# A change to a kernel

A Trainium2 kernel in raw Bass. Each change is traced through the code before it is run; then its result is given, and at the end why.

## The inputs

From the reference program:

~~~python
kernel_name = 'mk_xattn_ffn_d1_seqx_r8_d8a6bd'
~~~

The reference program's inputs, by name, type and shape:

~~~text
x: float32 [4, 512, 128]
ctx_1024: float32 [4, 154, 128]
mask_SxS2_ik0: int32 [512, 154]
L0_xattn_Wq: float32 [128, 128]
L0_xattn_bq: float32 [128]
L0_xattn_Wk: float32 [128, 128]
L0_xattn_bk: float32 [128]
L0_xattn_Wv: float32 [128, 128]
L0_xattn_bv: float32 [128]
L0_xattn_Wo: float32 [128, 128]
L0_xattn_bo: float32 [128]
L0_ffn_Wg: float32 [128, 16]
L0_ffn_W1: float32 [16, 128, 256]
L0_ffn_b1: float32 [16, 256]
L0_ffn_W11: float32 [16, 128, 256]
L0_ffn_b11: float32 [16, 256]
L0_ffn_W2: float32 [16, 256, 128]
L0_ffn_b2: float32 [16, 128]
L0_ffn_Ws1: float32 [128, 512]
L0_ffn_bs1: float32 [512]
L0_ffn_Ws11: float32 [128, 512]
L0_ffn_bs11: float32 [512]
L0_ffn_Ws2: float32 [512, 128]
L0_ffn_bs2: float32 [128]
~~~

## The kernel

This version passes the check below. Parts that the changes do not touch are left out, as marked.

~~~python
from contextlib import ExitStack
import concourse.bass as bass
from concourse import mybir
ALU = mybir.AluOpType
ACT = mybir.ActivationFunctionType
AX = mybir.AxisListType
F32 = mybir.dt.float32
F32R = mybir.dt.float32r
BF16 = mybir.dt.bfloat16
I32 = mybir.dt.int32
U32 = mybir.dt.uint32
P = 128
B, S, D = 4, 512, 128
# ... lines 14 to 18 left out
NE, H = 16, 256
NX = 18
NT = B * S // P
QT = S // P
TOK = B * S
# ... lines 24 to 26 left out
TILES = 2 * TOK // P + NE
SLOTS = TILES * P
RUN = TILES - 1
SETTLED = NE + 2 * (TOK - S) // P
PIECES = tuple((QT * c, QT) for c in range(B - 1)) + ((NT - QT, QT // 2), (NT - QT // 2, QT // 2))
GROUPS = (0, 4, 5, 1, 6, 7, 2, 8, 9, 3, 10, 11)
FILL = 8
XW = D + 2
# ... lines 35 to 53 left out
V_END = 16
CW = SKP + P
WE = 2 * H + 2 * D
WB = 2 * H + 4
WU = WB + D
RP = 5
RW = 8
# ... lines 61 to 66 stand in the diff
    def then(self, ins):
        self.k += 1
        ins.then_inc(self.sem, 1)
        self.eng.wait_ge(self.sem, self.i * self.per + (self.base + self.k))
    def enter(self, i, per, first):
        self.base, self.i, self.per, self.k = self.base + self.k - first * per, i, per, 0
    def leave(self, end):
        assert self.k == self.per, (self.k, self.per)
        self.base, self.i, self.per, self.k = self.base + end * self.per, 0, 0, 0
def reach(eng, sem, i, per, k):
    if isinstance(i, int) and i * per + k <= 0:
        return
    eng.wait_ge(sem, i * per + k)
# ... lines 80 to 85 left out
def build(nc, x, ctx_t, wq, wk, wv, wo, mask_q, mask_k, bias_cols, bv_rows, bo_rows, bs_rows, wg,
          w_shared, w_up, w_down, consts, out):
    stack = ExitStack()
    with stack:
# ... lines 90 to 93 left out
        slot_dram = nc.dram_tensor("slot_rows", (SLOTS, XW), F32, kind="Internal").ap()
        result_dram = nc.dram_tensor("result_rows", (SLOTS + 2 * TOK, D), F32, kind="Internal").ap()
# ... lines 96 to 98 left out
        xs = sb("xs", [P, NT, D])
        x_hi, x_lo = sb("x_hi", [P, TOK], F32R), sb("x_lo", [P, TOK], F32R)
# ... lines 101 to 115 left out
        on_t = sb("on_t", [P, S])
# ... lines 117 to 119 left out
        bsr = sb("bsr", [P, D])
        wg_s, wg_hl = sb("wg_s", [P, NE]), sb("wg_hl", [P, 2 * NE], F32R)
        w_raw = sb("w_raw", [P, 2, WE])
        up_b, one_b = sb("up_b", [P, P], BF16), sb("one_b", [P, P], BF16)
        w = sb("w", [P, 2, 2, 2 * H], F32R)
        wd = sb("wd", [P, NE, 2 * D])
        wr = sb("wr", [P, NE, WU])
        y_b = sb("y_b", [P, 2, D])
# ... lines 128 to 130 left out
        bor = sa("bor", [P, D])
        wo_s, bvr, ctx_s = sa("wo_s", [P, D]), sa("bvr", [P, D]), sa("ctx_s", [P, B, CW])
        identb = sa("identb", [P, P], BF16)
        mq_b, mk_b = sa("mq_b", [P, QT, SKM], BF16), sa("mk_b", [P, S], BF16)
        wq_hi, wq_lo = sa("wq_hi", [P, NG * P], F32R), sa("wq_lo", [P, NG * P], F32R)
        wk_hi, wk_lo = sa("wk_hi", [P, NG * P], F32R), sa("wk_lo", [P, NG * P], F32R)
        wv_hi, wv_lo = sa("wv_hi", [P, D], F32R), sa("wv_lo", [P, D], F32R)
# ... lines 138 to 144 left out
        v_all = sa("v_all", [P, 2, D])
        q_part, qs = sa("q_part", [P, 2, S], F32R), sa("qs", [P, NG, S], F32R)
# ... lines 147 to 149 left out
        wq_raw, wk_raw, wv_raw = ss("wq_raw", [P, NG * P]), ss("wk_raw", [P, NG * P]), ss("wv_raw", [P, D])
        mq_raw, mk_raw = ss("mq_raw", [P, QT, SK], I32), ss("mk_raw", [P, S], I32)
        setup.close()
        pf = sa("pf", [P, RP, S])
        o_s = sa("o_s", [P, S])
        rinv = sa("rinv", [P, QT, HG])
        on = sa("on", [P, QT, D])
# ... lines 157 to 162 left out
        e_s, e_h = sb("e_s", [P, 2, H]), sb("e_h", [P, RH, H])
        yo = sb("yo", [P, RO, D])
        xo = sb("xo", [P, NT, 2, D])
        f_s, f_h = sb("f_s", [P, 2, S]), sb("f_h", [P, RF, S])
        ps = stack.enter_context(nc.psum_tensor("ps", [P, 8, 512], F32))
        Q_, M_, KS_, ST_, O_, T_ = 0, 1, 2, 4, 6, 7
        AB_, SUM_ = 2, (0, 6)
# ... lines 170 to 175 stand in the diff
         q_part_done, qs_done, smax_mm, max_done, mt_mm, qmax_done, st_mm, exp_done, pv_mm, os_done, ot_mm,
         on_done, ont_mm, ont_done, x1_mm, x1_done, w_split, lg_done, ex_in, ex_done, copied, sel_done,
         rank_mm, rank_read, slots_done, sent, tile_known, te_summed, te_mm, a_mm, b_mm, silu_done, h_done, w2_mm,
         x2_done, tx_mm, xgt_done, meta_done, gate_mm, lin_mm, esilu_done, eh_done,
         ey_mm, yo_done, out_done, stored, ld_wk, ld_wq, ld_xr, ld_cr, ld_wr, pool_cleared, bias_done, wlo_done, scaled, routing_set, wk_split, biased, w_kept, y_summed, ld_d, ln_eps, half_set, kl_picked, bo_added, q_half, qs_half, mpad_done, q_first) = (sem(n) for n in (
            "ld_x ld_c ld_w ld_m ld_ctx ld_b zeroed dve_step cleared scanned "
            "consts_done whi_done ln_var ln_std ln_step normed turned_mm turned_hi turned_lo lgt_mm "
# ... lines 183 to 185 left out
            "w_split lg_done ex_in ex_done copied sel_done rank_mm rank_read slots_done sent tile_known te_summed te_mm a_mm b_mm "
            "silu_done h_done w2_mm x2_done tx_mm xgt_done meta_done "
            "gate_mm lin_mm esilu_done eh_done ey_mm yo_done out_done stored ld_wk ld_wq ld_xr ld_cr ld_wr pool_cleared bias_done wlo_done scaled routing_set wk_split biased w_kept y_summed ld_d ln_eps half_set kl_picked bo_added q_half qs_half mpad_done q_first").split())
# ... lines 189 to 191 left out
        ld_r = [sem(f"ld_r{i}") for i in range(len(PIECES))]
# ... lines 193 to 199 left out
        def _(sp):
            sp.dma_start(xs[:, 0:QT, :], x[:, 0:QT, :]).then_inc(ld_x, 16)
# ... lines 202 to 210 left out
            sp.dma_start(xs[:, QT:NT, :], x[:, QT:NT, :]).then_inc(ld_xr, 16)
# ... lines 212 to 214 left out
            for e in range(2):
                sp.dma_start(w_raw[:, e, :], w_shared[e, :, :]).then_inc(ld_f[e], 16)
# ... lines 217 to 222 left out
            rows = slot_dram.rearrange("(g j p) n -> g p j n", p=P, j=4)
            def load_rows(g):
# ... lines 225 to 227 left out
                sp.dma_start(xg[:, g % 2, :, :], rows[GROUPS[g]]).then_inc(ld_g[g % 2], 16)
            ring = [n for n in range(RUN) if block_of(n) >= NE]
            def load_weights(d):
                n = block_of(ring[d])
                e = sp.value_load(te[0:1, n:n + 1], min_val=0, max_val=NE - 1)
                if d >= RW:
                    sp.wait_ge(yo_done, ring[d - RW] + 1)
# ... lines 235 to 249 left out
            for n in range(RUN):
# ... lines 251 to 256 left out
            def load_results(i):
                t, count = PIECES[i]
                sp.dma_start(xo[:, t:t + count, :, :], pairs[:, t:t + count, :, :]).then_inc(ld_r[i], 16)
# ... lines 260 to 263 left out
            for r in range(RO):
                sp.wait_ge(returned[r], (RUN - r + RO - 1) // RO * 16)
            for i in range(B - 1, len(PIECES)):
                load_results(i)
            for i, (t, count) in enumerate(PIECES):
                sp.wait_ge(out_done, i + 1)
                sp.dma_start(out[:, t:t + count, :], xs[:, t:t + count, :]).then_inc(stored, 16)
            sp.wait_ge(zeroed, 16)
            sp.wait_ge(stored, 16 * len(PIECES))
        @block.vector
        def _(dve):
            chain = Chain(dve, dve_step)
            link = chain.then
            def statistics(tiles, rows):
                for t, row in zip(tiles, rows):
                    last = dve.bn_stats(bn[:, t, :], row)
                return last
            def block_statistics(c):
                tiles = range(QT * c, QT * c + QT)
                link(statistics(tiles, (xs[:, t, :] for t in tiles)))
# ... lines 284 to 286 left out
            def scales(cols):
                dve.wait_ge(ln_std, 2)
                dve.scalar_tensor_tensor(out=nmr[:, cols], in0=mv[:, cols, 0], scalar=-1.0, in1=rstd[:, cols],
                                         op0=ALU.mult, op1=ALU.mult).then_inc(scaled, 1)
            def norm_block(c):
                dve.wait_ge(ln_std, 1)
                for t in range(QT):
                    last = dve.tensor_scalar(xn_b[:, t, :], xs[:, t, :], mv[:, t, 0:1], rstd[:, t:t + 1],
# ... lines 295 to 298 left out
            def batch_statistics(b, nb):
                reach(dve, x1_done, b, 1, nb + 1)
                statistics(range(QT), (batch_rows(b, nb, q) for q in range(QT))).then_inc(ln_step, 1)
                reach(dve, ln_step, b, 1, nb + 1)
                for q in range(QT):
                    last = dve.bn_aggr(mv[:, q, :], bn[:, q, :])
                last.then_inc(ln_var, 1)
            def batch_norm(b, nb):
                reach(dve, ln_std, b, 1, nb + 3)
                reach(dve, turned_lo, b, 1, nb)
                reach(dve, copied, b, 1, nb)
                for q in range(QT):
                    last = dve.tensor_scalar(xn_b[:, q, :], batch_rows(b, nb, q), mv[:, q, 0:1], rstd[:, q:q + 1],
                                             ALU.subtract, ALU.mult)
                last.then_inc(normed, 1)
            def batch_low(b, nb):
                reach(dve, turned_hi, b, 1, nb + 1)
                tok = bass.ds((b + nb) * S, S)
                dve.tensor_tensor(x_lo[:, tok], ps[:, T_, :], x_hi[:, tok].bitcast(F32), ALU.subtract).then_inc(turned_lo, 1)
# ... lines 318 to 321 left out
            def read_logits(b):
# ... lines 323 to 326 left out
                dve.tensor_tensor(lg[:, tiles, :], parts[:, :, 1, :], lg[:, tiles, :], ALU.add).then_inc(lg_done, 1)
            def pick(b, step):
                tiles = range(QT * b, QT * b + QT)
                cols = slice(QT * b, QT * b + QT)
# ... lines 331 to 346 left out
                else:
                    dve.tensor_tensor(sel[:, cols, :], one1[:, cols, :], one2[:, cols, :], ALU.add).then_inc(sel_done, 1)
                    dve.tensor_tensor(m2[:, cols].unsqueeze(2), top[:, :, 1:2], top[:, :, 0:1], ALU.subtract).then_inc(ex_in, 1)
            def gates(b):
                dve.wait_ge(ex_done, b + 1)
                tiles = slice(QT * b, QT * b + QT)
                for k, side in enumerate((-0.5, 0.5)):
                    dve.tensor_scalar(xr[k][:, tiles, D:D + 1], four(ex, b).unsqueeze(2), side, 0.5, ALU.mult, ALU.add)
            def per_row(v):
                return v.unsqueeze(1).to_broadcast([P, QT, NE])
            def slots(b, step):
                tiles = slice(QT * b, QT * b + QT)
                if step == 0:
                    dve.wait_ge(routing_set, 6)
                    dve.wait_ge(rank_mm, b + 1)
                    link(dve.tensor_tensor(cum[:, b + 1, :], ps[:, M_, QT * NE:QT * NE + NE], cum[:, b, :], ALU.add))
                    dve.tensor_tensor(rank[:, :, :], ps[:, M_, 0:QT * NE].rearrange("p (t e) -> p t e", e=NE),
                                      per_row(cum[:, b, :]), ALU.add).then_inc(rank_read, 1)
                elif step == 1:
                    link(dve.tensor_scalar(full_up[:, :], cum[:, b + 1, :], 1.0, float(P - 1), ALU.max, ALU.add))
                    link(dve.tensor_scalar(full_up[:, :], full_up[:, :], 7, None, ALU.logical_shift_right))
                    link(dve.tensor_copy(nb[:, b + 1, :], full_up[:, :]))
                elif step == 2:
                    link(dve.tensor_tensor(delta[:, b, :], nb[:, b + 1, :], nb[:, b, :], ALU.subtract))
                    dve.tensor_tensor_scan(end[:, b, :], delta[:, b, :], zero[:, 0:NE],
                                           end[:, b - 1, NE - 1:NE] if b else float(NE), ALU.add, ALU.add).then_inc(scanned, 1)
                    dve.wait_ge(rank_read, b + 1)
                    link(dve.tensor_tensor(piece[:, :, :], rank[:, :, :], per_row(thr[:, b, :]), ALU.is_ge))
                    dve.wait_ge(scanned, b + 1)
                    link(dve.tensor_tensor(q_new[:, b, :], end[:, b, :], nb[:, b + 1, :], ALU.subtract))
                elif step == 3:
                    link(dve.tensor_tensor(q_jump[:, b, :], q_new[:, b, :], q_last[:, b, :], ALU.subtract))
                    link(dve.tensor_tensor(piece[:, :, :], piece[:, :, :], per_row(q_jump[:, b, :]), ALU.mult))
                    link(dve.tensor_tensor(piece[:, :, :], piece[:, :, :], per_row(q_last[:, b, :]), ALU.add))
                    link(dve.scalar_tensor_tensor(out=rank[:, :, :], in0=piece[:, :, :], scalar=float(P),
                                                  in1=rank[:, :, :], op0=ALU.mult, op1=ALU.add))
                else:
                    for k, one in enumerate((one1, one2)):
                        link(dve.tensor_tensor(scr2[:, tiles, :], one[:, tiles, :], rank[:, :, :], ALU.mult))
                        link(dve.tensor_reduce(slot_f[:, k, tiles], scr2[:, tiles, :], AX.X, ALU.add))
                    dve.tensor_copy(slot[:, :, tiles], slot_f[:, :, tiles]).then_inc(slots_done, 1)
            def next_blocks(b):
                dve.tensor_scalar(thr[:, b + 1, :], nb[:, b + 1, :], float(P), None, ALU.mult)
                link(dve.scalar_tensor_tensor(out=q_step[:, :], in0=delta[:, b, :], scalar=0.0, in1=q_jump[:, b, :],
                                              op0=ALU.is_gt, op1=ALU.mult))
                link(dve.tensor_tensor(q_last[:, b + 1, :], q_last[:, b, :], q_step[:, :], ALU.add))
            def tile_experts():
                link(dve.tensor_scalar(past[:, :, :], end[:, :, :], cst[:, C_ROW:C_ROW + 1], None, ALU.is_le))
                link(dve.tensor_reduce(te_part[:, :], past[:, :, :], AX.X, ALU.add))
                link(dve.scalar_tensor_tensor(out=te_one[:, 0:B], in0=past[:, :, NE - 1], scalar=-float(NE), in1=te_part[:, :],
                                              op0=ALU.mult, op1=ALU.add))
                dve.tensor_reduce(te_col[:, :], te_one[:, :], AX.X, ALU.add).then_inc(te_summed, 1)
            def low_block(c):
                dve.wait_ge(xhi_done, c + 1)
                dve.tensor_tensor(x_lo[:, c * S:(c + 1) * S], ps[:, T_, :],
                                  x_hi[:, c * S:(c + 1) * S].bitcast(F32), ALU.subtract).then_inc(xlo_done, 1)
# ... lines 403 to 410 left out
            def low_weights(count, hi, lo, raw):
                dve.wait_ge(whi_done, count)
# ... lines 413 to 437 left out
            def key_stack(b, m):
# ... lines 439 to 441 left out
                dve.scalar_tensor_tensor(out=k_stack[:, m % 2, :], in0=ps[:, key_bank(b, m), 0:SKP],
                                         scalar=vec[:, V_BK + m % 4:V_BK + m % 4 + 1], in1=k_part[:, m % 2, :].bitcast(F32),
                                         op0=ALU.add, op1=ALU.subtract).then_inc(k_stack_done, 1)
            def q_stack(b, m):
                reach(dve, q_part_done, b, 4, m + 1)
                reach(dve, st_mm, b, 20, 5 * m + 5 - 20)
                dve.scalar_tensor_tensor(out=qs[:, m % 4, :], in0=ps[:, Q_, :],
                                         scalar=vec[:, V_BQ + m % 4:V_BQ + m % 4 + 1], in1=q_part[:, m % 2, :].bitcast(F32),
                                         op0=ALU.add, op1=ALU.subtract).then_inc(qs_done, 1)
            def first_queries():
                for i in range(2):
                    cols = slice(S // 2 * i, S // 2 * i + S // 2)
# ... lines 454 to 457 left out
                    last = dve.scalar_tensor_tensor(out=qs[:, 0, cols], in0=ps[:, (Q_, O_)[i], cols], scalar=vec[:, V_BQ:V_BQ + 1],
                                                    in1=q_part[:, 0, cols].bitcast(F32), op0=ALU.add, op1=ALU.subtract)
                    last.then_inc((qs_half, qs_done)[i], 1)
            def row_max(b, m, step):
                a = step % 2
                for i in range(2):
                    reach(dve, smax_mm, b, 32, 8 * m + 2 * step + i + 1)
                    dve.tensor_reduce(mpad[:, m % 2, step // 2 * 2 + i, 96 + 2 * a:98 + 2 * a],
# ... lines 466 to 477 left out
            def value_rows(b, nb):
# ... lines 479 to 481 left out
                dve.tensor_tensor(v_all[:, :, :], ps[:, M_, 0:2 * D].rearrange("p (a n) -> p a n", a=2),
                                  bvr[:, :].unsqueeze(1).to_broadcast([P, 2, D]), ALU.add).then_inc(v_done, 1)
            def add_attention(b, nb):
# ... lines 485 to 488 left out
                dve.tensor_tensor(xs[:, tiles, :], ps[:, T_, :].rearrange("p (q d) -> p q d", q=QT), xs[:, tiles, :],
                                  ALU.add).then_inc(x1_done, 1)
            def batch(b):
                last = b == B - 1
                for g in range(NG):
# ... lines 494 to 496 left out
                    if b == 0 and g == 1:
                        scales(slice(QT, NT))
# ... lines 499 to 506 left out
                    if g == 0 and b >= 2:
                        slots(b - 2, 0)
# ... lines 509 to 516 left out
                    if g == 0 and b >= 2:
                        slots(b - 2, 1)
                    if g == 1 and b:
                        add_attention(b, -1)
                        batch_statistics(b, -1)
                    if g == 2 and b:
                        batch_low(b, -1)
                    if next2:
                        q_stack(b, g + 2)
                    if g == 3 and last:
                        for step in range(1, 4):
                            pick(b - 1, step)
# ... lines 529 to 536 left out
                    if g == 0 and b >= 2:
                        slots(b - 2, 2)
                        slots(b - 2, 3)
                    if g == 2 and b >= 2:
                        gates(b - 2)
                        slots(b - 2, 4)
                        next_blocks(b - 2)
                    if next2:
                        row_max(b, g + 2, 0)
                    if g == 1 and b:
                        batch_norm(b, -1)
# ... lines 548 to 564 left out
            def linear_half(k):
                u = k % 4
                dve.wait_ge(b_mm, k + 1)
                dve.wait_ge(silu_done, k + 1)
                if k >= RF:
                    dve.wait_ge(w2_mm, QT * ((k - RF) // 4) + QT)
                dve.scalar_tensor_tensor(out=f_h[:, k % RF, :], in0=ps[:, AB_ + 2 * (k % 2) + 1, :],
                                         scalar=vec[:, V_B11 + u:V_B11 + u + 1], in1=f_s[:, k % 2, :],
                                         op0=ALU.add, op1=ALU.mult).then_inc(h_done, 1)
            def add_shared(c):
                dve.wait_ge(w2_mm, QT * c + QT)
                rows = xs[:, QT * c:QT * c + QT, :]
                dve.tensor_tensor(rows, ps[:, SUM_[c % 2], :].rearrange("p (q d) -> p q d", q=QT), rows,
                                  ALU.add).then_inc(x2_done, 1)
            def publish_tiles():
                dve.wait_ge(te_mm, 1)
# ... lines 581 to 624 stand in the diff
                dve.tensor_copy(gate[:, cols].unsqueeze(2), xg[:, g % 2, :, D:D + 1])
                dve.tensor_tensor(dest[:, cols].unsqueeze(2), xg[:, g % 2, :, D + 1:D + 2],
                                  cst[:, C_SPARE + 4 * g:C_SPARE + 4 * g + 4].unsqueeze(2),
                                  ALU.max).then_inc(meta_done, 1)
            def hidden(n):
                dve.wait_ge(lin_mm, n + 1)
                if n >= RH:
                    dve.wait_ge(ey_mm, n - RH + 1)
                for c in range(2):
                    dve.wait_ge(esilu_done, 2 * n + c + 1)
                    cols = slice(P * c, P * c + P)
                    dve.scalar_tensor_tensor(out=e_h[:, n % RH, cols], in0=ps[:, B_ + n % 2, cols],
                                             scalar=up_weights(n)[:, 2 * H + 2 + c:2 * H + 3 + c], in1=e_s[:, n % 2, cols],
                                             op0=ALU.add, op1=ALU.mult).then_inc(eh_done, 1)
            def result(n):
# ... lines 640 to 643 left out
                dve.tensor_tensor(y_b[:, n % 2, :], ps[:, Y_ + n % 2, 0:D], up_weights(n)[:, WB:WB + D],
                                  ALU.add).then_inc(y_summed, 1)
                dve.wait_ge(y_summed, n + 1)
                dve.tensor_scalar(yo[:, n % RO, :], y_b[:, n % 2, :], gate[:, n:n + 1], None,
                                  ALU.mult).then_inc(yo_done, 1)
            meta(0)
            for n in range(RUN + 2):
                if n < RUN:
                    hidden(n)
                if n >= 2:
# ... lines 654 to 664 stand in the diff
                reach(pool, k_stack_done, b, 4, m + 1)
                reach(pool, st_mm, b, 20, 5 * m + 5 - 20)
                for j in range(HG):
                    pool.tensor_scalar(ks[:, HG * (m % 4) + j, :], k_stack[:, m % 2, :],
                                       cst[:, C_SELM + j:C_SELM + j + 1],
                                       cst[:, C_SELO + j:C_SELO + j + 1], ALU.mult, ALU.add).then_inc(ks_done, 1)
                reach(pool, ksl_done, b, 4, m)
# ... lines 672 to 675 left out
                pool.tensor_tensor(ksl[:, m % 4, :, :], kl_part[:, :, :],
                                   cst[:, C_LAST:C_LAST + HG * 32].rearrange("p (j i) -> p j i", j=HG),
                                   ALU.add).then_inc(ksl_done, 1)
# ... lines 679 to 681 left out
            def values(b, m):
                reach(pool, v_done, b, 1, m // 4 + 1)
                reach(pool, pv_mm, b, 20, 5 * m + 5 - 20)
                cols = slice(32 * (m % 4), 32 * (m % 4) + 32)
                pool.tensor_copy(vx[:, HG * (m % 4):HG * (m % 4) + HG, 0:DK],
                                 v_all[:, 0, cols].rearrange("p (h d) -> p h d", d=DK)).then_inc(vx_done, 1)
                pool.tensor_tensor(vl[:, m % 4, :, 0:DK],
                                   v_all[:, 1, cols].rearrange("p (j d) -> p j d", d=DK),
                                   cst[:, C_QUAD:C_QUAD + HG].unsqueeze(2).to_broadcast([P, HG, DK]),
                                   ALU.mult).then_inc(vl_done, 1)
            def split_weights(e):
                pool.wait_ge(ld_f[e], 16)
                pool.tensor_copy(w[:, e, 0, :], w_raw[:, e, 0:2 * H]).then_inc(w_split, 1)
                pool.wait_ge(w_split, 2 * e + 1)
                pool.tensor_tensor(w[:, e, 1, :], w_raw[:, e, 0:2 * H], w[:, e, 0, :].bitcast(F32), ALU.subtract).then_inc(w_split, 1)
            def inverse_std(count, cols):
                pool.tensor_scalar(var[:, cols], mv[:, cols, 1], EPS, None, ALU.add).then_inc(ln_eps, 1)
                pool.wait_ge(ln_eps, count)
                pool.tensor_tensor(rstd[:, cols], var[:, cols], half[:, cols], ALU.pow).then_inc(ln_std, 1)
            def batch_inverse_std(b, nb):
                reach(pool, ln_var, b, 1, nb + 3)
                inverse_std(b + nb + 3, slice(0, QT))
# ... lines 704 to 712 left out
            def routing_constants():
# ... lines 714 to 717 left out
                for k in range(2):
                    pool.tensor_copy(xr[k][:, :, D + 1:D + 2],
                                     cst[:, C_DEST + NT * k:C_DEST + NT * k + NT].unsqueeze(2)).then_inc(routing_set, 1)
            def batch(b):
                last = b == B - 1
                for g in range(NG):
                    if b == 0 and g == 3:
                        pool.wait_ge(ld_wr, 32)
                        pool.wait_ge(xn_done, B)
                        pool.dma_start(xs[:, :, :], bor[:, :].unsqueeze(1).to_broadcast([P, NT, D]),
                                       accum_op=ALU.add).then_inc(bo_added, 16)
                    if b == 1 and g == 1:
                        pool.wait_ge(ld_b, 16)
                        pool.wait_ge(ld_d, 32)
                        pool.dma_start(wr[:, :, WB:WB + D], bsr[:, :].unsqueeze(1).to_broadcast([P, NE, D]),
                                       accum_op=ALU.add).then_inc(biased, 16)
# ... lines 734 to 743 left out
                    if b == 0 and g == 0:
                        pool.wait_ge(ln_var, 2)
                        inverse_std(2, slice(QT, NT))
# ... lines 747 to 758 left out
            inverse_std(1, slice(0, QT))
# ... lines 760 to 774 left out
            for n in range(RUN):
                pool.wait_ge(yo_done, n + 1)
# ... lines 777 to 780 left out
        def _(act):
            def batch_high(b, nb):
                reach(act, turned_mm, b, 1, nb + 1)
                act.activation(x_hi[:, bass.ds((b + nb) * S, S)], ps[:, T_, :], ACT.Copy).then_inc(turned_hi, 1)
# ... lines 785 to 791 left out
            def norm_rows(c):
                act.wait_ge(scaled, 1)
                act.wait_ge(xt_done, c)
                for q in range(QT):
                    t = QT * c + q
                    last = act.activation(xn_b[:, q, :], xs[:, t, :], ACT.Identity, bias=nmr[:, t:t + 1],
                                          scale=rstd[:, t:t + 1])
                last.then_inc(xn_done, 1)
            def high_block(c):
                act.wait_ge(xt_done, c + 1)
                act.activation(x_hi[:, c * S:(c + 1) * S], ps[:, T_, :], ACT.Copy).then_inc(xhi_done, 1)
# ... lines 803 to 840 left out
            def batch(b):
                last = b == B - 1
                for g in range(NG):
# ... lines 844 to 864 left out
                    if g == 2 and b:
                        batch_high(b, -1)
# ... lines 867 to 877 left out
            def first_queries():
                for i in range(2):
                    act.wait_ge((q_first, q_mm)[i], 1)
                    cols = slice(S // 2 * i, S // 2 * i + S // 2)
                    act.activation(q_part[:, 0, cols], ps[:, (Q_, O_)[i], cols], ACT.Identity, bias=mbq[:, 0:1],
# ... lines 883 to 902 left out
            def silu(k):
                u = k % 4
                act.wait_ge(a_mm, k + 1)
                reach(act, h_done, 0, 0, k - 1)
                act.activation(f_s[:, k % 2, :], ps[:, AB_ + 2 * (k % 2), :], ACT.Silu,
                               bias=vec[:, V_B1 + u:V_B1 + u + 1]).then_inc(silu_done, 1)
            outputs(B - 1, NG - 1)
            silu(0)
            turned_outputs(B - 1, 0)
# ... lines 912 to 925 stand in the diff
                if g >= 2:
                    act.wait_ge(lin_mm, 4 * (g - 1))
                act.activation(x_t[:, g % 2, :], ps[:, TX_ + g % 2, :], ACT.Copy).then_inc(xgt_done, 1)
            def silu_tile(n):
                act.wait_ge(gate_mm, n + 1)
                for c in range(2):
                    if n >= 2:
                        act.wait_ge(eh_done, 2 * (n - 2) + c + 1)
                    cols = slice(P * c, P * c + P)
                    act.activation(e_s[:, n % 2, cols], ps[:, A_ + n % 2, cols], ACT.Silu,
                                   bias=up_weights(n)[:, 2 * H + c:2 * H + c + 1]).then_inc(esilu_done, 1)
            x_group(0)
            for n in range(RUN):
# ... lines 939 to 944 stand in the diff
                pe.matmul(out_ap, w_hi_ap, m_hi_ap, start=start, stop=False)
                pe.matmul(out_ap, w_hi_ap, m_lo_ap, start=False, stop=False)
                return pe.matmul(out_ap, w_lo_ap, m_hi_ap, start=False, stop=stop)
            def turn_block(c):
                pe.wait_ge(xn_done, c + 1)
                if c >= 2:
# ... lines 951 to 954 left out
            def keep_clock(count):
                for i in range(count):
# ... lines 957 to 960 left out
            def keys(b, m):
                reach(pe, ctx_split, b, 1, m // 4 + 1)
                reach(pe, qs_done, b, 4, m)
                w = slice(P * (m % 4), P * (m % 4) + P)
                split_mm(ps[:, key_bank(b, m), 0:SKP], wk_hi[:, w], wk_lo[:, w], c_hi[:, 0:SKP], c_lo[:, 0:SKP]).then_inc(k_mm, 1)
            def queries(b, m):
# ... lines 967 to 969 left out
                tok = bass.ds(b * S + m // 4 * S, S)
                w = slice(P * (m % 4), P * (m % 4) + P)
                split_mm(ps[:, Q_, :], wq_hi[:, w], wq_lo[:, w], x_hi[:, tok], x_lo[:, tok]).then_inc(q_mm, 1)
            def values(b, nb):
                reach(pe, qmax_done, b, 4, 4 * nb)
                reach(pe, lg_done, b, 1, nb - 1)
                for a, w in enumerate((slice(0, P), slice(SKP, SKP + P))):
                    last = split_mm(ps[:, M_, D * a:D * a + D], c_hi[:, w], c_lo[:, w], wv_hi[:, :], wv_lo[:, :])
                last.then_inc(v_mm, 1)
            def score_rows(b, m, step):
                a = step % 2
                if b or m or step >= 2:
# ... lines 982 to 984 left out
                for i in range(2):
                    q = step // 2 * 2 + i
                    reach(pe, max_done, b, 32, 8 * m + 2 * step + i - 1)
                    o = ps[:, KS_ + i, 0:2 * SKM].rearrange("p (c k) -> p c k", c=2)
                    if a == 0:
                        pe.matmul(o, identb[:, :], mq_b[:, q:q + 1, :].to_broadcast([P, 2, SKM]), start=True, stop=False,
                                  skip_group_check=True)
                    pe.matmul(o, qs[0:96, m % 4, P * q:P * q + P], ks[0:96, h:h + 2, 0:SKM],
                              start=False, stop=True, skip_group_check=True).then_inc(smax_mm, 1)
# ... lines 994 to 1004 left out
            def scores(b, m, t):
# ... lines 1006 to 1012 left out
                else:
                    if t <= 2:
                        pe.matmul(o, identb[:, :], mk_b[:, :], start=True, stop=False, skip_group_check=True)
                    lhs = ks[:, HG * g + t - 1, 0:P]
                pe.matmul(o, lhs, qs[:, g, :], start=t == 0, stop=True, skip_group_check=True).then_inc(st_mm, 1)
            def weighted(b, m, t):
                n, g = 5 * m + t, m % 4
                reach(pe, exp_done, b, 20, 5 * m + (1, 5, 5, 5, 5)[t])
                if t == 0:
# ... lines 1022 to 1024 left out
                    last = pe.matmul(ps[:, O_, :], vl[:, g, :, :], pf[:, n % RP, :], start=True, stop=False,
                                     skip_group_check=True)
                else:
                    j = t - 1
                    last = pe.matmul(ps[32 * j:32 * j + 32, O_, :], vx[:, HG * g + j, :], pf[:, n % RP, :],
                                     start=False, stop=True, skip_group_check=True)
# ... lines 1031 to 1043 left out
            def turn_normed(b, nb):
                reach(pe, normed, b, 1, nb + 1)
                if nb:
                    reach(pe, on_done, b, 4, 1)
                for q in range(QT):
                    last = pe.transpose(ps[:, T_, P * q:P * q + P], xn_b[:, q, :], ident)
                last.then_inc(turned_mm, 1)
            def logits(b, nb):
                reach(pe, turned_lo, b, 1, nb + 1)
                reach(pe, qmax_done, b, 4, 4)
                reach(pe, rank_read, b, 1, nb)
                for q in range(QT):
                    tok = bass.ds((b + nb) * S + P * q, P)
                    o = ps[:, M_, 2 * NE * q:2 * NE * q + 2 * NE]
                    pe.matmul(o, x_hi[:, tok], wg_hl[:, :], start=True, stop=False, skip_group_check=True)
                    last = pe.matmul(o[:, 0:NE], x_lo[:, tok], wg_hl[:, 0:NE], start=False, stop=True,
                                     skip_group_check=True)
                last.then_inc(lgt_mm, 1)
            def rank_rows(b):
                pe.wait_ge(routing_set, 6)
                pe.wait_ge(sel_done, b + 1)
                picks = sel[:, QT * b:QT * b + QT, :]
                for t in range(QT):
                    pe.matmul(ps[:, M_, QT * NE:QT * NE + NE], one_b[:, :], picks[:, t, :], start=t == 0,
                              stop=t == QT - 1, skip_group_check=True)
                pe.matmul(ps[:, M_, 0:QT * NE], up_b[:, :], picks.rearrange("p t e -> p (t e)"), start=True, stop=True,
                          skip_group_check=True)
                for t in range(QT - 1):
                    n = QT - 1 - t
                    last = pe.matmul(ps[:, M_, NE * (t + 1):QT * NE].rearrange("p (a e) -> p a e", e=NE), one_b[:, :],
                                     picks[:, t:t + 1, :].to_broadcast([P, n, NE]), start=False, stop=True,
                                     skip_group_check=True)
                last.then_inc(rank_mm, 1)
# ... lines 1077 to 1087 left out
            def batch(b):
                last = b == B - 1
                for g in range(NG):
# ... lines 1091 to 1096 left out
                    if g == 0 and b >= 2:
                        rank_rows(b - 2)
# ... lines 1099 to 1111 left out
                    if g == 2 and b:
                        turn_normed(b, -1)
# ... lines 1114 to 1121 left out
                    if last and g == 3:
                        rank_rows(b - 1)
# ... lines 1124 to 1132 left out
                    if g == 2 and b:
                        logits(b, -1)
            def first_queries():
                pe.wait_ge(xhi_done, 1)
                pe.wait_ge(wk_split, 2)
                w = slice(0, P)
                halves = ((Q_, slice(0, S // 2)), (O_, slice(S // 2, S)))
                for bank, cols in halves:
                    pe.matmul(ps[:, bank, cols], wq_hi[:, w], x_hi[:, cols], start=True, stop=False)
                    pe.matmul(ps[:, bank, cols], wq_lo[:, w], x_hi[:, cols], start=False, stop=False)
                pe.wait_ge(xlo_done, 1)
                for (bank, cols), done in zip(halves, (q_first, q_mm)):
                    pe.matmul(ps[:, bank, cols], wq_hi[:, w], x_lo[:, cols], start=False, stop=True).then_inc(done, 1)
# ... lines 1146 to 1159 left out
            score_rows(0, 0, 3)
            pe.wait_ge(mpad_done, 2)
            turn_max(0, 0)
            keep_clock(2)
            scores(0, 0, 0)
            pe.wait_ge(consts_done, 2)
            scores(0, 0, 1)
# ... lines 1167 to 1180 stand in the diff
                for q in tiles:
                    for u in range(4):
                        last = pe.matmul(ps[:, SUM_[c % 2], P * q:P * q + P],
                                         f_h[:, (4 * c + u) % RF, P * q:P * q + P],
                                         w_raw[:, u // 2, 2 * H + P * (u % 2):2 * H + P * (u % 2) + P],
                                         start=u == 0, stop=u == 3)
                    last.then_inc(w2_mm, 1)
            def tile_row():
                pe.wait_ge(te_summed, 1)
# ... lines 1190 to 1225 stand in the diff
            def turn_rows(g):
                pe.wait_ge(ld_g[g % 2], 16 + 16 * (g // 2))
                if g >= 2:
                    pe.wait_ge(xgt_done, g - 1)
                for j in range(4):
                    last = pe.transpose(ps[:, TX_ + g % 2, P * j:P * j + P], xg[:, g % 2, j, 0:D], ident)
                last.then_inc(tx_mm, 1)
            def up(n):
# ... lines 1234 to 1238 left out
                rows = x_t[:, g % 2, P * (n % 4):P * (n % 4) + P]
                if n >= 2:
                    pe.wait_ge(esilu_done, 2 * (n - 1))
                for c in range(2):
                    last = pe.matmul(ps[:, A_ + n % 2, P * c:P * c + P], weights[:, P * c:P * c + P], rows,
                                     start=True, stop=True)
                last.then_inc(gate_mm, 1)
                if n >= 2:
                    pe.wait_ge(eh_done, 2 * (n - 1))
                for c in range(2):
                    last = pe.matmul(ps[:, B_ + n % 2, P * c:P * c + P], weights[:, H + P * c:H + P * c + P], rows,
                                     start=True, stop=True)
                last.then_inc(lin_mm, 1)
            def down(n, e):
                pe.wait_ge(eh_done, 2 * n + 2)
                if n >= 2:
                    pe.wait_ge(yo_done, n - 1)
                o = ps[:, Y_ + n % 2, 0:D]
                for c in range(2):
                    last = pe.matmul(o, e_h[:, n % RH, P * c:P * c + P],
                                     wd[:, bass.ds(e, 1), D * c:D * c + D].rearrange("p a n -> p (a n)"),
                                     start=c == 0, stop=c == 1)
# ... lines 1261 to 1267 stand in the diff
            for n in range(RUN + 2):
                if n % 4 == 1 and n // 4 + 1 < TILES // 4:
                    turn_rows(n // 4 + 1)
                if n < RUN:
# ... lines 1272 to 1281 stand in the diff
    p = np.arange(P)
    c[:, C_ID:C_ID + P] = np.eye(P)
    c[:, C_MQ] = p // 32 == 1
    c[:, C_MK] = p // 32 == 2
    for j in range(HG):
        c[:, C_HEAD + j] = (p < 96) & ((p % 32) // DK == j)
        before = j - 2 if j >= 2 else -1
# ... lines 1289 to 1308 left out
def kernel(x, ctx_1024, mask_SxS2_ik0, L0_xattn_Wq, L0_xattn_bq, L0_xattn_Wk, L0_xattn_bk, L0_xattn_Wv, L0_xattn_bv,
# ... lines 1310 to 1314 left out
    def stacked(w):
        return np.tile(np.asarray(w).T.reshape(D, NG, 1, 32), (1, 1, 4, 1)).reshape(D, NG * P)
    def stacked_bias(v):
        return np.tile(np.asarray(v).reshape(NG, 1, 32), (1, 4, 1)).reshape(NG, P).T
    def halves(w):
        return np.stack([w[..., 0:H], w[..., H:2 * H]])
    ctx_t = np.zeros((D, B, CW), np.float32)
# ... lines 1322 to 1327 left out
    def chunks(w):
        return np.asarray(w).reshape(-1, 2, P, D).transpose(0, 2, 1, 3).reshape(-1, P, 2 * D)
    b1, b11 = (halves(v).reshape(4, P).T for v in (L0_ffn_bs1, L0_ffn_bs11))
    biases = np.concatenate([np.asarray(v).reshape(NE, 2, P) for v in (L0_ffn_b1, L0_ffn_b11)], axis=1).transpose(0, 2, 1)
    b2 = np.tile(np.asarray(L0_ffn_b2).reshape(NE, 1, D), (1, P, 1))
    arrays = {
        "x": np.asarray(x).reshape(NT, P, D).transpose(1, 0, 2),
# ... lines 1335 to 1355 left out
    out = nc.dram_tensor("out", (P, NT, D), F32, kind="ExternalOutput").ap()
    build(nc, *aps, out)
    r = run_bass_kernel_spmd(nc, [arrays], core_ids=[0])
    return r.results[0]["out"].transpose(1, 0, 2).reshape(B, S, D)
~~~

## The check

Each version is built for the chip and then run in the instruction-level simulator with its race detector on. The run must end, and the outputs must be finite and agree with the reference within bounds. A version can fail by a data race, a semaphore race, a deadlock, NaN or inf, wrong values, a read of memory that it has not written, or a refusal by the build. The simulator fills memory that was never written with NaN and refuses most reads of bytes that still belong to an earlier tile. The race detector takes semaphore waits and drains, with what follows from them, as order. Queue order serves between TensorE's matmuls and transposes, except in the row-tile case below; on another engine it does not order a compute instruction's write after an earlier compute instruction's read, whatever the distance. It also counts as data races, when nothing orders them, two engines on one PSUM bank and 32-partition quadrant, reads included; two matmuls from different row tiles of one tiling mode into one bank and quadrant; and two Pool instructions in which different Q7 cores both read or both write the same 16 partitions, the cores being counted from each operand's start partition. A wait on an engine's compute instruction covers its earlier compute instructions. Most reads of SBUF or PSUM bytes last written under another tensor's name are refused, padding included.

## Change 1, to the kernel above

~~~diff
--- before.py
+++ after.py
@@ -61,6 +61,7 @@
 RH = 3
 RF = 8
 RO = 8
+EARLY = 4 * (B - 1)
 class Chain:
     def __init__(self, eng, sem):
         self.eng, self.sem, self.base, self.i, self.per, self.k = eng, sem, 0, 0, 0, 0
@@ -170,6 +171,8 @@
         def key_bank(b, m):
             return M_ if b == 0 and m == 0 else Q_
         TX_, A_, B_, Y_ = 0, 2, 4, 6
+        def last_bank(q):
+            return (TX_, Y_)[q // 2] + q % 2
         (ld_x, ld_c, ld_w, ld_m, ld_ctx, ld_b, zeroed, dve_step, cleared, scanned, consts_done, whi_done, ln_var, ln_std, ln_step, normed, turned_mm, turned_hi, turned_lo, lgt_mm,
          xn_done, xt_done, xhi_done, xlo_done, ctx_hi_done, ctx_split, k_mm,
          k_part_done, k_stack_done, ks_done, ksl_done, v_mm, v_done, rinv_done, vx_done, vl_done, q_mm,
@@ -581,44 +584,37 @@
                 dve.tensor_copy(te[:, :], ps[0:1, M_, 0:TILES]).then_inc(tile_known, 1)
             last = B - 1
             gates(last - 1)
-            slots(last - 1, 0)
+            for step in range(3):
+                slots(last - 1, step)
             normalize(last, NG - 1)
-            slots(last - 1, 1)
+            for step in range(3, 5):
+                slots(last - 1, step)
             linear_half(0)
-            slots(last - 1, 2)
-            slots(last - 1, 3)
             add_attention(last, 0)
+            batch_statistics(last, 0)
             linear_half(1)
-            batch_statistics(last, 0)
             linear_half(2)
+            batch_norm(last, 0)
+            next_blocks(last - 1)
             linear_half(3)
-            batch_norm(last, 0)
-            slots(last - 1, 4)
+            batch_low(last, 0)
             linear_half(4)
-            batch_low(last, 0)
-            next_blocks(last - 1)
-            linear_half(5)
             read_logits(last)
             for step in range(4):
                 pick(last, step)
+            gates(last)
+            for step in range(5):
+                slots(last, step)
+            linear_half(5)
+            tile_experts()
             linear_half(6)
-            gates(last)
-            for step in range(3):
-                slots(last, step)
             linear_half(7)
-            for step in range(3, 5):
-                slots(last, step)
-            linear_half(8)
-            tile_experts()
-            linear_half(9)
+            publish_tiles()
             add_shared(0)
-            publish_tiles()
-            for k in range(10, 16):
+            for k in range(8, EARLY):
                 linear_half(k)
-                if k == 13:
-                    add_shared(1)
+            add_shared(1)
             add_shared(2)
-            add_shared(3)
             def meta(g):
                 dve.wait_ge(ld_g[g % 2], 16 * (g // 2) + 16)
                 cols = slice(4 * g, 4 * g + 4)
@@ -654,11 +650,24 @@
                     result(n - 2)
                 if n % 4 == 2 and n // 4 + 1 < TILES // 4:
                     meta(n // 4 + 1)
-            for i, (t, count) in enumerate(PIECES):
+            def add_results(i):
+                t, count = PIECES[i]
                 dve.wait_ge(ld_r[i], 16)
                 rows = xs[:, t:t + count, :]
                 link(dve.tensor_tensor(rows, rows, xo[:, t:t + count, 0, :], ALU.add))
-                dve.tensor_tensor(rows, rows, xo[:, t:t + count, 1, :], ALU.add).then_inc(out_done, 1)
+                return dve.tensor_tensor(rows, rows, xo[:, t:t + count, 1, :], ALU.add)
+            for c in range(B - 1):
+                linear_half(EARLY + c)
+                add_results(c).then_inc(out_done, 1)
+            linear_half(EARLY + B - 1)
+            for i in range(B - 1, len(PIECES)):
+                link(add_results(i))
+                t, count = PIECES[i]
+                q = t % QT
+                dve.wait_ge(w2_mm, QT * (B - 1) + q + count)
+                dve.tensor_tensor(xs[:, t:t + count, :], xs[:, t:t + count, :],
+                                  ps[:, last_bank(q):last_bank(q) + count, 0:D],
+                                  ALU.add).then_inc(out_done, 1)
         @block.gpsimd
         def _(pool):
             def key_stacks(b, m):
@@ -912,14 +921,11 @@
             silu(1)
             silu(2)
             silu(3)
+            batch_high(B - 1, 0)
             silu(4)
-            batch_high(B - 1, 0)
-            silu(5)
             copy_rows(B - 1, 0)
-            silu(6)
             gate_exp(B - 1)
-            silu(7)
-            for k in range(8, 16):
+            for k in range(5, EARLY):
                 silu(k)
             def x_group(g):
                 act.wait_ge(tx_mm, g + 1)
@@ -939,6 +945,8 @@
                 silu_tile(n)
                 if n % 4 == 1 and n // 4 + 1 < TILES // 4:
                     x_group(n // 4 + 1)
+            for k in range(EARLY, 4 * B):
+                silu(k)
         @block.tensor
         def _(pe):
             def split_mm(out_ap, w_hi_ap, w_lo_ap, m_hi_ap, m_lo_ap, start=True, stop=True):
@@ -1167,14 +1175,18 @@
             score_rows(0, 1, 0)
             for b in range(B):
                 batch(b)
+            def first_half(k, m):
+                if m == 0:
+                    reach(pe, silu_done, 0, 0, k - 1)
+                else:
+                    reach(pe, h_done, 0, 0, k - 1)
+                e, u, tok = k % 4 // 2, k % 2, slice(k // 4 * S, k // 4 * S + S)
+                cols = slice(H * m + P * u, H * m + P * u + P)
+                split_mm(ps[:, AB_ + 2 * (k % 2) + m, :], w[:, e, 0, cols], w[:, e, 1, cols], x_hi[:, tok],
+                         x_lo[:, tok]).then_inc((a_mm, b_mm)[m], 1)
             def first(k):
-                reach(pe, silu_done, 0, 0, k - 1)
-                reach(pe, h_done, 0, 0, k - 1)
-                e, u, tok = k % 4 // 2, k % 2, slice(k // 4 * S, k // 4 * S + S)
-                for m, done in ((0, a_mm), (1, b_mm)):
-                    cols = slice(H * m + P * u, H * m + P * u + P)
-                    split_mm(ps[:, AB_ + 2 * (k % 2) + m, :], w[:, e, 0, cols], w[:, e, 1, cols], x_hi[:, tok],
-                             x_lo[:, tok]).then_inc(done, 1)
+                for m in range(2):
+                    first_half(k, m)
             def second(c, tiles):
                 pe.wait_ge(h_done, 4 * c + 4)
                 reach(pe, x2_done, 0, 0, c - 1)
@@ -1190,36 +1202,44 @@
                 pe.matmul(ps[:, M_, 0:TILES], te_col[:, :].to_broadcast([P, P]), ident[:, 0:TILES], start=True,
                           stop=True).then_inc(te_mm, 1)
             pe.wait_ge(w_split, 4)
-            first(0)
+            first_half(0, 0)
             turn_out(B - 1, NG - 1)
-            first(1)
+            first_half(0, 1)
             turn_batch(B - 1, 0)
+            first_half(1, 0)
             project(B - 1, 0)
+            first_half(1, 1)
             first(2)
             first(3)
+            turn_normed(B - 1, 0)
             first(4)
-            first(5)
-            turn_normed(B - 1, 0)
+            logits(B - 1, 0)
+            first_half(5, 0)
             second(0, (0, 1))
-            logits(B - 1, 0)
+            rank_rows(B - 1)
+            first_half(5, 1)
+            second(0, (2, 3))
             first(6)
-            second(0, (2,))
-            rank_rows(B - 1)
             first(7)
+            tile_row()
             first(8)
-            second(0, (3,))
+            second(1, (0, 1))
             first(9)
-            second(1, (0, 1))
             second(1, (2, 3))
             first(10)
-            tile_row()
             first(11)
-            first(12)
-            second(2, (0, 1))
-            for k in range(13, 16):
-                first(k)
-            second(2, (2, 3))
-            second(3, (0, 1))
+            second(2, (0, 1, 2, 3))
+            def last_second():
+                c = B - 1
+                for u in range(4):
+                    pe.wait_ge(h_done, 4 * c + u + 1)
+                    for q in range(QT):
+                        last = pe.matmul(ps[:, last_bank(q), 0:P],
+                                         f_h[:, (4 * c + u) % RF, P * q:P * q + P],
+                                         w_raw[:, u // 2, 2 * H + P * (u % 2):2 * H + P * (u % 2) + P],
+                                         start=u == 0, stop=u == 3)
+                        if u == 3:
+                            last.then_inc(w2_mm, 1)
             def expert_of(n):
                 i = block_of(n)
                 return pe.value_load(te[0:1, i:i + 1], min_val=0, max_val=NE - 1) if i >= NE else i
@@ -1261,7 +1281,6 @@
                 last.then_inc(ey_mm, 1)
             pe.wait_ge(x2_done, B - 1)
             turn_rows(0)
-            second(3, (2, 3))
             pe.wait_ge(tile_known, 1)
             pe.wait_ge(ld_d, 32)
             experts = {0: expert_of(0)}
@@ -1272,10 +1291,16 @@
                     up(n)
                 if 1 <= n < RUN:
                     experts[n] = expert_of(n)
-                if n == 2:
-                    pe.wait_ge(x2_done, B)
                 if n >= 2:
                     down(n - 2, experts.pop(n - 2))
+            pe.wait_ge(esilu_done, 2 * RUN)
+            first_half(EARLY, 0)
+            pe.wait_ge(eh_done, 2 * RUN)
+            first_half(EARLY, 1)
+            for k in range(EARLY + 1, 4 * B):
+                first(k)
+            pe.wait_ge(yo_done, RUN)
+            last_second()
 def constants():
     import numpy as np
     c = np.zeros((P, C_END), np.float32)
~~~

### Trace

1. Hunks in order.
- `EARLY = 4 * (B - 1)` = 12.
- `last_bank(q)` gives banks 0, 1, 6, 7.
- DVE: slots(2) is grouped, the half order is changed, `linear_half(12..15)` and `add_shared(3)` leave the early part, and `publish_tiles` moves.
- DVE tail: `add_results`, four halves, and a final add from PSUM into `xs` (`w2_mm`, `out_done`).
- ACT: `batch_high` comes before `silu(4)`; `silu(12..15)` goes to the end.
- PE: `first` is split into `first_half` with one wait each; the early order is changed; `last_second` is new; `second(3, ...)` and the wait `x2_done, B` are gone; the tail waits on `esilu_done`, `eh_done` and `yo_done`.

2. Constants: RUN = 47, PIECES = (0,4),(4,4),(8,4),(12,2),(14,2). `last_bank(0):+2` is banks 0:2 and `last_bank(2):+2` is 6:8. The operand `ps[:, 0:2, 0:128]` is [128,2,128], as are the `xs` rows. It is one PSUM input on VectorE, which is legal. The sum's start column is 0 in each bank.

3. Does a split wait drop an order? Half (k,0) writes bank 2+2(k%2), whose reader is `silu(k-2)`; `silu_done >= k-1` covers it. Half (k,1) writes the next bank, read by `linear_half(k-2)`; `h_done >= k-1` covers it. For k=5: banks 4 and 5, needing silu_done 4 and h_done 4. For k=0 and 1 no wait is issued; (0,0) keeps its old place and the others come later than before, so whatever ordered the attention readers of banks 2 to 5 is still ahead.

4. Could the early order deadlock? PE: (0,0), turn_out, (0,1), turn_batch, (1,0), project, (1,1), first(2). DVE passes slots(2), since rank_rows(2) is in PE's batch 3, then normalize, then half 0, which needs b_mm 1 and silu_done 1; both precede project. first(2) needs h_done 1, which half 0 gives. first(3) needs h_done 2, from half 1 after add_attention, which needs only project. turn_normed needs batch_norm, after half 2: b_mm 3 is issued and `silu(2)` needs h_done 1. No cycle so far.

5. Next, `batch_low` needs turned_hi 4. ACT runs `batch_high` after `silu(3)` (a_mm 4, h_done 2), with turned_mm issued after first(3). Half 3 before it needs silu_done 4, which precedes `batch_high`. first(4) needs h_done 3, and logits needs turned_lo 4. Half 4 needs `silu(4)`, right after `batch_high`. `read_logits` then has lgt_mm 4.

6. `gates(3)` needs gate_exp, behind copy_rows only, and ex_in comes from pick. `slots(3,0)` needs rank_mm 4. PE reaches rank_rows after (5,0), needing silu_done 4, and second(0,(0,1)), needing h_done 4; sel_done 4 is already given. Half 5 follows `tile_experts`; (5,1) is queued after rank_rows and needs h_done 4. first(6) needs h_done 5 and first(7) needs 6. `tile_row` needs te_summed, already given. `publish_tiles` after half 7 has te_mm. second(1) needs h_done 8, given. first(10) needs h_done 9: half 8 sits behind `add_shared(0)`, with w2_mm 4. second(2) needs h_done 12 and x2_done 1, both reachable. Every wait closes.

7. Does regrouping slots lose a same-engine order? Each step of slots(2) ends in a link or is followed by a wait (`rank_read`, `scanned`). `next_blocks(2)` moves after batch_norm; its reads `nb`, `delta` and `q_jump` were written before linked instructions, and its own last link comes before slots(3). `thr[:, 3]` is its first, unlinked write, covered by the links behind it.

8. Is bank 1 safe? logits waits rank_read 3; rank_rows waits sel_done 4, after `read_logits`; tile_row waits te_summed, after slots(3,0)'s reads; turn_rows(1) follows `tile_known`. Bank 7: turn_normed waits normed 4, later on DVE than the add_attention read.

9. Are expert banks free at n=0 and 1? `up(0)` and `up(1)` have no esilu wait and write banks 2 to 5. Their last readers are silu and halves 10 and 11. second(2) waited `h_done >= 12`, and half 11 waited silu_done 12, so all four are covered. Bank 0 (add_shared(2)) and bank 6 (add_shared(1)) are covered by `x2_done, B - 1` = 3, exactly the three increments made. The removed wait for 4 could never be met now, and no printed line still asks for it.

10. `f_h` reuse: halves 12 to 15 wait w2_mm 4*1+4 = 8, the reads of entries 4 to 7 by second(1). `f_s[:, 0]` for `silu(12)` waits h_done 11, the reader half 10.

11. Tail banks. (12,0) writes bank 2 after esilu_done 94, i.e. every tile's two silus. (12,1) writes bank 3, and 13 writes banks 4 and 5, after eh_done 94 as well. `last_second` writes 0 and 1: their reader is x_group, the last being g=11 at n=41, earlier on ACT than silu_tile(46), so the esilu wait covers it. Banks 6 and 7 are read by result(n), and `yo_done, RUN` = 47 covers the last two.

12. Does the tail hang? DVE finishes result(46) using down(46), queued before. Half 12 needs a_mm/b_mm 13 and `silu(12)`, whose needs hold. add_results(0) waits ld_r[0], whose issue on SP precedes the stores. first(14) needs h_done 13 and first(15) needs 14, given by halves 12 and 13. `last_second` asks 13 to 16, reached after half 15. SP issues ld_r[3] and ld_r[4] before waiting out_done. The unprinted conditions of load_results cannot be inspected.

13. Counts: second(0..2) gives 12. At u=3, q=0..3 give 13 to 16. Piece 3 (q=0) waits 12+0+2 = 14, with banks 0 and 1 complete; PE is then in 6 and 7, different banks. Piece 4 waits 16. Accumulation of the four q's is interleaved, but each has its own bank, so a `start` clears only its own bits, which agrees with the Trainium skill's PSUM page on the 2 KiB zero region.

14. Values and stores: `xs` rows 12 to 15 get both expert rows, a link, then the shared sum; pieces 0 to 2 received theirs in add_shared. add_results returns an instruction that takes exactly one increment, out_done or link. out_done totals 5, each after its rows are final. `x_hi`/`x_lo` of block 3 were ordered to PE by turned_lo 4 at logits.

15. Weighing: no fault follows from the printed lines. The riskiest new access is `last_second` writing banks 6 and 7, closed by `pe.wait_ge(yo_done, RUN)`, with the DVE read of 0:2 closed by w2_mm 14. The remaining doubt is in unprinted waits and tensor placement. The forecast is that the version passes.

Verdict before the run: it passes the check (chance of passing: 85 in 100).

### Result

The version passed the check. It also gave the right result on a Trainium2 chip.

## Why change 1 passed

A near version failed with a data race:

~~~text
PsumBankConflict: PSUM bank conflict (core 0): DVE READ(ps) and the earlier PE WRITE(ps) both use PSUM bank 6, partitions 0-31, and nothing orders them: the earlier instruction is PE instruction #1282 and engine DVE is only synchronized with PE instructions through #1280.
Prior Instruction I-6485 :  PE Matmult out=[dt.float32@ps_set+3456:[[4096, 128], [1, 128]]] in=[dt.float32@w_raw_set+1408:[[1536, 128], [1, 128]], dt.float32@f_h_set+3968:[[4096, 128], [1, 128]]] start_tensor_calc=False stop_tensor_calc=True tile_size=(128, 128) tile_position=(0, 0)  update:S[w2_mm]++1
[cut]
~~~

From that version to this one:

~~~diff
--- before.py
+++ after.py
@@ -172,4 +172,6 @@
             return M_ if b == 0 and m == 0 else Q_
         TX_, A_, B_, Y_ = 0, 2, 4, 6
+        def last_bank(q):
+            return (TX_, Y_)[q // 2] + q % 2
         (ld_x, ld_c, ld_w, ld_m, ld_ctx, ld_b, zeroed, dve_step, cleared, scanned, consts_done, whi_done, ln_var, ln_std, ln_step, normed, turned_mm, turned_hi, turned_lo, lgt_mm,
          xn_done, xt_done, xhi_done, xlo_done, ctx_hi_done, ctx_split, k_mm,
@@ -665,5 +667,5 @@
                 dve.wait_ge(w2_mm, QT * (B - 1) + q + count)
                 dve.tensor_tensor(xs[:, t:t + count, :], xs[:, t:t + count, :],
-                                  ps[:, SUM_[(B - 1) % 2], P * q:P * (q + count)].rearrange("p (q d) -> p q d", d=D),
+                                  ps[:, last_bank(q):last_bank(q) + count, 0:D],
                                   ALU.add).then_inc(out_done, 1)
         @block.gpsimd
@@ -1233,8 +1235,8 @@
                     pe.wait_ge(h_done, 4 * c + u + 1)
                     for q in range(QT):
-                        last = pe.matmul(ps[:, SUM_[c % 2], P * q:P * q + P],
+                        last = pe.matmul(ps[:, last_bank(q), 0:P],
                                          f_h[:, (4 * c + u) % RF, P * q:P * q + P],
                                          w_raw[:, u // 2, 2 * H + P * (u % 2):2 * H + P * (u % 2) + P],
-                                         start=u == 0, stop=u == 3, skip_group_check=True)
+                                         start=u == 0, stop=u == 3)
                         if u == 3:
                             last.then_inc(w2_mm, 1)
~~~

The weakest place is the tail. `last_second` runs u outside q, and VectorE reads the first two sums while TensorE may still be writing the others. `last_bank(q)` puts the four sums in banks 0, 1, 6 and 7. Piece 3 waits `w2_mm` for 12 + 0 + 2 = 14 and reads banks 0 and 1 only; the matmuls still open are in 6 and 7. Piece 4 waits for 16. Before that, `pe.wait_ge(yo_done, RUN)` frees banks 6 and 7 from the expert results.

The near version kept all four sums in bank 6 and read two of them after `w2_mm` 14. The message says DVE is synchronized with PE only through #1280, while #1282 writes `ps_set+3456` = 6 * 512 + 384, which is q = 3. Disjoint columns do not help. The rule, from the message and the Trainium skill's PSUM page, is that two engines on one bank and quadrant need an order.

Separate banks also matter for the values. In one bank each `start=u == 0` matmul would clear the bits of the earlier sums, so q = 0, 1 and 2 would lose their u = 0 term at u = 1. The PSUM page supports this; it was not run as a separate failure.

The trace in hindsight. The forecast was right. Step 13 decided it: waits 14 and 16, banks 0 and 1 against 6 and 7, and one bank for each interleaved sum.

Step 7 is false where it says "Each step of slots(2) ends in a link or is followed by a wait (`rank_read`, `scanned`)": step 4 ends with the `slot` copy that increments `slots_done`, and neither named wait follows it. Nothing printed afterwards depends on that copy.

Step 6 is false where it says "Half 5 follows `tile_experts`": the new code calls `linear_half(5)` first and `tile_experts()` after it. So `te_summed` is not "already given" by the `h_done` 6 that first(7) waits for. The wait in `tile_row` still closes, because `tile_experts` comes next on VectorE and its printed lines wait for nothing from TensorE.

Step 3 rested on left-out lines for the attention readers of banks 2 to 5. Steps 5 and 6 took the waits of `read_logits`, `pick` and `gate_exp` from names, and step 12 left the conditions of `load_results` open. The passing run settles these doubts for the checker; the chip run gave the right result.

To carry over. When matmuls are reordered so that several accumulation groups are open at once and a consumer reads some before the rest finish, check that the unread groups lie in other PSUM banks or quadrants than the read ones, and that no group's `start` falls in the bank and quadrant of another open group.
